# A change to a kernel

A Trainium2 kernel in raw Bass. Each change is traced through the code before it is run; then its result is given, and at the end why.

## The inputs

The reference program's inputs, by name, type and shape:

~~~text
x: float32 [16, 128, 256]
ctx_1024: float32 [16, 128, 256]
mask_Bx1xS2_ik1: int32 [16, 1, 128]
L0_ffn_in_proj_w: float32 [4, 768, 256]
L0_ffn_in_proj_b: float32 [4, 768]
L0_ffn_out_proj_w: float32 [4, 256, 256]
L0_ffn_out_proj_b: float32 [4, 256]
L0_ffn_ln1_w: float32 [4, 256]
L0_ffn_ln1_b: float32 [4, 256]
L0_ffn_lin1_w: float32 [4, 1024, 256]
L0_ffn_lin1_b: float32 [4, 1024]
L0_ffn_lin2_w: float32 [4, 256, 1024]
L0_ffn_lin2_b: float32 [4, 256]
L0_ffn_ln2_w: float32 [4, 256]
L0_ffn_ln2_b: float32 [4, 256]
L0_ffn_gate_w: float32 [4, 256]
L0_ffn_gate_b: float32 [4]
L1_xattn_Wq: float32 [256, 256]
L1_xattn_bq: float32 [256]
L1_xattn_Wk: float32 [256, 256]
L1_xattn_bk: float32 [256]
L1_xattn_Wv: float32 [256, 256]
L1_xattn_bv: float32 [256]
L1_xattn_Wo: float32 [256, 256]
L1_xattn_bo: float32 [256]
L1_ffn_index_b: int32 [512]
L1_ffn_index_t: int32 [512]
L1_ffn_sw1: float32 [128, 256]
L1_ffn_sb1: float32 [128]
L1_ffn_sw2: float32 [128, 256]
L1_ffn_sb2: float32 [128]
L1_ffn_sw3: float32 [256, 128]
L1_ffn_sb3: float32 [256]
L1_ffn_s_ln_g: float32 [128]
L1_ffn_s_ln_b: float32 [128]
L1_ffn_sg_w: float32 [1, 256]
L1_ffn_sg_b: float32 [1]
L1_ffn_eg_w: float32 [8, 256]
L1_ffn_eg_b: float32 [8]
L1_ffn_exp_bias: float32 [8]
L1_ffn_ew1: float32 [8, 128, 256]
L1_ffn_eb1: float32 [8, 128]
L1_ffn_ew2: float32 [8, 128, 256]
L1_ffn_eb2: float32 [8, 128]
L1_ffn_ew3: float32 [8, 256, 128]
L1_ffn_eb3: float32 [8, 256]
L1_ffn_sel_ln_g: float32 [128]
L1_ffn_sel_ln_b: float32 [128]
~~~

## The kernel

This version passes the check below. Parts that the changes do not touch are left out, as marked.

~~~python
import concourse.bass as bass
from concourse import mybir
from contextlib import ExitStack
B, S, D = 16, 128, 256
KC = D // 128
H, HD = 16, 16
E, TOPK = 4, 2
DFF = 1024
FC = DFF // 128
EM, HM, M = 8, 128, 512
MT = M // 128
UNITS = B * TOPK
# ... lines 13 to 17 left out
W_QKV, W_OUT, W_L1, W_L2 = 0, KC * 3 * D, KC * 4 * D, KC * 4 * D + KC * DFF
W_EXP = W_L2 + FC * D
W_ALL = E * W_EXP
WCH = W_ALL // B
W_CAUS = KC * 4 * D
# ... lines 23 to 29 left out
V_ALL = E * V_EXP
U_S12, U_S3, U_SG, U_SB, U_EG, U_EB, U_GB, U_XB = 0, 256, 512, 640, 768, 896, 1024, 1033
U_ALL = U_XB + EM
R_STAGE, R_TVEC, R_COMB = 0, 2 * TCH + 160, 2304
R_FIN = R_COMB + MT * 3 * D
# ... lines 35 to 41 stand in the diff
    ALU = mybir.AluOpType
    ACT = mybir.ActivationFunctionType
    AX = mybir.AxisListType
    ds = bass.ds
    stack = ExitStack()
    with stack:
        def sb(name, shape, dt=f32):
            return stack.enter_context(nc.sbuf_tensor(name, shape, dt))
        ps = stack.enter_context(nc.psum_tensor("ps", [128, 8, 512], f32))
        x = sb("x", [128, B * D])
# ... lines 52 to 58 stand in the diff
        gate_b = sb("gate_b", [128, E])
        ones = sb("ones", [128, 128])
        gmean = sb("gmean", [128, KC, B])
        gw = sb("gw", [128, KC, E])
# ... lines 63 to 67 left out
        qk = sb("qk", [128, 2 * D])
# ... lines 69 to 71 left out
        khm = sb("khm", [128, KC, 2, 128], bf16)
        klm = sb("klm", [128, KC, 2, 128], bf16)
# ... lines 74 to 88 left out
        xh = sb("xh", [128, KC, 128], bf16)
        xl = sb("xl", [128, KC, 128], bf16)
        h = sb("h", [128, DFF])
        hh = sb("hh", [128, FC, 128], bf16)
        hl = sb("hl", [128, FC, 128], bf16)
# ... lines 94 to 108 left out
        vc = stage[:, :, :].rearrange("p a w -> p (a w)")[:, W_CAUS:W_CAUS + 4 * D]
# ... lines 110 to 112 left out
        comb = vec[:, R_COMB:R_COMB + MT * 3 * D]
# ... lines 114 to 118 left out
        def sem(name):
            return stack.enter_context(nc.semaphore(name))
        (x_in0, x_in1, x_in2, ctx_in00, ctx_in01, ctx_in10, ctx_in11, cst_in, kst_in, mask_in, w_in0, w_in1, vec_in, b1_in, gw_in, wc_in, vc_in,
         tvec_in) = (sem(n) for n in (
# ... lines 123 to 125 left out
        cst_ready, ones_ready, vones_ready, b1_zero, b1_hi, b1_ready, w_hi_ready, w_lo_ready, wc_hi_ready, wc_ready = (
            sem(n) for n in ("cst_ready", "ones_ready", "vones_ready", "b1_zero", "b1_hi", "b1_ready", "w_hi_ready",
                             "w_lo_ready", "wc_hi_ready", "wc_ready"))
        (a_stats, a_var, a_veps, a_rstd, a_q, a_T, a_hi, a_split, a_s, a_m01, a_neg, a_sm, a_sn, a_max, a_bias,
         a_p, a_pT, a_pTs, a_pv, a_rsum, a_keep, a_x, a_gstats, a_gvar, a_gveps, a_grstd, a_g, a_gm, a_gmean) = (
            sem("a_" + n) for n in ("stats", "var", "veps", "rstd", "q", "T", "hi", "split", "s", "m01", "neg", "sm",
                                    "sn", "max", "bias", "p", "pT", "pTs", "pv", "rsum", "keep", "x", "gstats", "gvar",
                                    "gveps", "grstd", "g", "gm", "gmean"))
        g_prod, g_log, g_fill, g_dve, g_exp, g_ready = (
            sem("g_" + n) for n in ("prod", "log", "fill", "dve", "exp", "ready"))
        (y_stats, y_var, y_veps, y_rstd, y_ready, yT_psum, yT_hi, yT_ready) = (
            sem("y_" + n) for n in ("stats", "var", "veps", "rstd", "ready", "T_psum", "T_hi", "T_ready"))
        (qk_psum, v_psum, qk_sb, v_sb, qkT_psum, qkT_hi, qk_split, s_psum, m_max, m_hi, m_split, mT_psum, mT_sb, st_psum,
         pT_a, pT_b, oT_psum, oT_sb, o_row, o_rsum, o_sb, oo_psum, oo_hi, oo_split, proj_psum, ybo_ready) = (
            sem(n) for n in ("qk_psum", "v_psum", "qk_sb", "v_sb", "qkT_psum", "qkT_hi", "qk_split", "s_psum", "m_max", "m_hi",
                             "m_split", "mT_psum", "mT_sb", "st_psum", "pT_a", "pT_b", "oT_psum", "oT_sb", "o_row",
                             "o_rsum", "o_sb", "oo_psum", "oo_hi", "oo_split", "proj_psum", "ybo_ready"))
        (res1, l1_stats, l1_var, l1_veps, l1_rstd, l1_xn, l1_g, x1_ready, x1b_ready) = (
            sem(n) for n in ("res1", "l1_stats", "l1_var", "l1_veps", "l1_rstd", "l1_xn", "l1_g", "x1_ready",
                             "x1b_ready"))
        (x1T_psum, x1T_hi, x1T_split, h_a, h_b, h_sb_a, h_sb_b, hT_a, hT_b, hh_a, hh_b, hl_a, hl_b, ff_psum,
         res2, l2_stats, l2_var, l2_veps, l2_rstd, l2_xn, l2_g, y2_ready, x_acc) = (
            sem(n) for n in ("x1T_psum", "x1T_hi", "x1T_split", "h_a", "h_b", "h_sb_a", "h_sb_b", "hT_a", "hT_b",
                             "hh_a", "hh_b", "hl_a", "hl_b", "ff_psum", "res2", "l2_stats", "l2_var", "l2_veps",
                             "l2_rstd", "l2_xn", "l2_g", "y2_ready", "x_acc"))
        c_ctx, tw_in0, tw_in1, tw_hi, tw_lo, s_comb, s_shared, s_out = (
            sem("c_" + n) for n in ("ctx", "tw_in0", "tw_in1", "tw_hi", "tw_lo", "comb", "shared", "out"))
        s_stats, s_var, s_veps, s_rstd, s_y, s_yT, s_yhi, s_ysplit, s_h, s_hb, s_e, s_e1, s_r, s_a = (
            l1_stats, l1_var, l1_veps, l1_rstd, l1_xn, x1T_psum, x1T_hi, x1T_split, h_a, h_sb_a, h_b, h_sb_b, l1_g, hT_a)
        s_g, s_gst, s_gvar, s_gveps, s_grs, s_gn, s_gg, s_z, s_zT, s_zhi, s_zsplit, s_o, s_sh, s_sum = (
            hT_b, l2_stats, l2_var, l2_veps, l2_rstd, l2_xn, l2_g, y2_ready, hh_b, hh_a, hl_a, ff_psum, res2, x1_ready)
        tg_in, tb_in, idx_in, row_in, tg_hi, tg_split, d_gidx, d_sidx, d_idx, d_gather, d_gshared, d_chain, d_out = (
            sem("d_" + n) for n in ("tg_in", "tb_in", "idx_in", "row_in", "tg_hi", "tg_split", "gidx", "sidx", "idx", "gather", "gshared",
                                    "chain", "out"))
        d_xT, d_xhi, d_xsplit, d_gl, d_gb, d_ge, d_sel, d_diff, d_we, d_oT, d_oTs = (
            a_T, a_hi, a_split, a_s, a_bias, a_p, a_max, a_keep, a_pTs, a_pT, a_m01)
        d_bc, d_ohb, d_xm, d_h, d_e, d_var, d_veps, d_rstd, d_gn, d_gg, d_z, d_zT, d_zhi, d_zsplit, d_zm, d_o, d_fin = (
            a_pv, a_neg, a_gm, a_x, a_rsum, a_var, a_veps, a_rstd, a_q, a_g, a_sm, a_sn, a_gstats, a_gvar, a_grstd,
            a_gmean, a_gveps)
        C1, D1 = UNITS + 1, B + 1
# ... lines 166 to 178 left out
        ohb = w_hi[:, free:free + MT * EM * 128].rearrange("p (t e k) -> p t e k", t=MT, k=128)
        free += MT * EM * 128
        xm = w_hi[:, free:free + 2 * EM * 2 * KC * 128].rearrange("p (a e c k) -> p a e c k", a=2, e=EM, k=128)
        free += 2 * EM * 2 * KC * 128
        zm = w_hi[:, free:free + 2 * EM * 2 * 128].rearrange("p (a e c k) -> p a e c k", a=2, e=EM, k=128)
        xT = w_lo[:, T_ALL:T_ALL + MT * 2 * KC * 128].rearrange("p (t c k) -> p t c k", t=MT, k=128)
        zT = w_lo[:, T_ALL + 2048:T_ALL + 2560].rearrange("p (a c k) -> p a c k", a=2, k=128)
        ident = cst[:, C_ID:C_ID + 128]
        mask_eo = [cst[:, C_ME:C_ME + 1], cst[:, C_MO:C_MO + 1]]
        att = ps[:, 0:4, :].rearrange("p g (s k) -> p g s k", k=128)
        selb = kst[:, K_SEL:K_SEL + 512].rearrange("p (s k) -> p s k", k=128)
        causb = kst[:, K_CS:K_CS + 256].rearrange("p (s k) -> p s k", k=128)
# ... lines 191 to 197 stand in the diff
        yca_hi, yca_lo = (ycT_hi, hh), (ycT_lo, hl)
        block = stack.enter_context(nc.Block())
        @block.sync
        def _(sp):
# ... lines 202 to 206 left out
            sp.dma_start(mask_i, mask_d.broadcast_to([128, B * S])).then_inc(mask_in, 16)
# ... lines 208 to 211 left out
            sp.dma_start(kraw, kst_d).then_inc(kst_in, 16)
            sp.dma_start(x[:, 4 * D:], x_d[:, 4 * D:]).then_inc(x_in2, 16)
            sp.dma_start(idx_i[:, 0, :], ib_d).then_inc(idx_in, 16)
# ... lines 215 to 222 stand in the diff
                             vec_d[:, ds(e * V_EXP, V_EXP)].broadcast_to([128, V_EXP])).then_inc(vec_in, 16)
            def next_of_pair(i, parity, with_ctx):
                for j in range(2):
                    sp.wait_ge(w_lo_ready, i * 2 + (j + 1))
                    sp.dma_start(stage[:, j, :], w_d[:, ds(i * (2 * WCH) + (2 + j) * WCH, WCH)]).then_inc(
                        w_in1 if j else w_in0, 16)
                    if with_ctx:
                        sp.wait_ge(a_x, i * 2 + (j + 1))
                        sp.dma_start(ctx_a[parity][j], ctx_d[:, ds(i * (2 * D) + (4 + j) * D, D)]).then_inc(
                            ctx_in[parity][j], 16)
            assert E == PAIRS // 2
# ... lines 234 to 237 left out
            bias_rows(E - 1)
# ... lines 239 to 242 left out
            sp.dma_start(vc, vc_d.broadcast_to([128, 4 * D])).then_inc(vc_in, 16)
            sp.wait_ge(a_x, B)
            sp.dma_start(ctxc[:, :], ctx_d[:, 0:D]).then_inc(c_ctx, 16)
            sp.wait_ge(yT_psum, B + 1)
            sp.dma_start(ctxc[:, :], ctx_d[:, D:2 * D]).then_inc(c_ctx, 16)
            sp.wait_ge(yT_psum, B + 2)
            sp.dma_start(ctxc[:, :], ctx_d[:, 2 * D:3 * D]).then_inc(c_ctx, 16)
            sp.wait_ge(y2_ready, UNITS)
            sp.dma_start(tstage[:, 0, :], tw_d[:, 0:TCH]).then_inc(tw_in0, 16)
            sp.dma_start(tstage[:, 1, :], tw_d[:, TCH:2 * TCH]).then_inc(tw_in1, 16)
            sp.dma_start(tvec, tvec_d.broadcast_to([128, U_ALL])).then_inc(tvec_in, 16)
            sp.dma_start(tg[:, :, :], tg_d).then_inc(tg_in, 16)
            sp.dma_start(row_i[:, 0, :], ibr_d.broadcast_to([128, M])).then_inc(row_in, 16)
            sp.dma_start(row_i[:, 1, :], itr_d.broadcast_to([128, M])).then_inc(row_in, 16)
            sp.dma_start(pos, pos_d.broadcast_to([128, M])).then_inc(row_in, 16)
            def next_weights(c, j):
                sp.wait_ge(tw_lo, c - 1)
                sp.dma_start(tstage[:, j, :], tw_d[:, ds(c * TCH, TCH)]).then_inc(tw_in1 if j else tw_in0, 16)
            def next_context(b):
                sp.wait_ge(yT_psum, b + B)
                sp.dma_start(ctxc[:, :], ctx_d[:, ds(b * D, D)]).then_inc(c_ctx, 16)
            def put_tokens(b):
                sp.wait_ge(s_y, b + C1)
                sp.dma_start(comb_d[ds(b * S, S), 0:D], x[:, ds(b * D, D)]).then_inc(s_comb, 16)
                sp.dma_start(comb_d[ds(b * S, S), D:2 * D], t1[:, :]).then_inc(s_comb, 16)
            def put_shared(b):
                sp.wait_ge(s_sum, b + C1)
                sp.dma_start(shared_d[ds(b * S, S), :], acc[:, :]).then_inc(s_shared, 16)
                sp.dma_start(out[ds(b * S, S), :], fin[:, :]).then_inc(s_out, 16)
# ... lines 272 to 295 left out
            sp.wait_ge(s_shared, 16 * (B + 1))
            sp.wait_ge(s_out, 16 * (B + 1))
            sp.wait_ge(d_out, 16 * MT)
        @block.tensor
        def _(pe):
            mm = nc.tensor.matmul
            def transposed(src, bank, c0, n):
                for j in range(n):
                    last = nc.tensor.transpose(ps[:, bank, c0 + 128 * j:c0 + 128 * (j + 1)], src(j), ident)
                return last
            def split_products(dst, lhs_hi, lhs_lo, rhs_hi, rhs_lo, chunks, first=True, final=True):
                for j in range(chunks):
                    mm(dst, lhs_hi(j), rhs_hi(j), start=(first and j == 0), stop=False)
                    mm(dst, lhs_lo(j), rhs_hi(j), start=False, stop=False)
                    last = mm(dst, lhs_hi(j), rhs_lo(j), start=False, stop=(final and j == chunks - 1))
# ... lines 311 to 313 left out
            def gate_means(i):
                for j in range(2):
                    pe.wait_ge(a_g, i * 2 + (j + 1))
                    for c in range(KC):
                        last = mm(ps[:, 4 * j + 3, c:c + 1], tg2[j][:, 128 * c:128 * c + 128], ones[:, 0:1],
                                  start=True, stop=True)
                    last.then_inc(a_gm, 1)
            def pair(i, parity, gate, turn):
                n = [i * 2 + (j + 1) for j in range(2)]
                ctx = ctx_a[parity]
                for j in range(2):
# ... lines 325 to 327 left out
                    transposed(lambda c: ctx[j][:, 128 * c:128 * c + 128], 4 * j, 256, KC).then_inc(a_T, 1)
# ... lines 329 to 338 left out
                for j in range(2):
                    pe.wait_ge(a_pTs, n[j])
                    if gate is not None:
                        pe.wait_ge(a_gmean, gate * 2 + (j + 1))
# ... lines 343 to 351 left out
            for c in range(KC):
                last = mm(ps[:, 5, 0:B * E], ones[:, :], gprod[:, c, :, :].rearrange("p b e -> p (b e)"),
                          start=(c == 0), stop=(c == KC - 1))
            last.then_inc(g_log, 1)
            def dense(bank, count):
                for _ in range(count):
                    mm(ps[:, bank, :], identb[:, :], kst[:, 0:512], start=True, stop=True)
            def prep(k, with_ctx, bank=4):
                pe.wait_ge(y_ready, k + 1)
                last = transposed(lambda c: y[:, 128 * c:128 * c + 128], bank, 0, KC)
                if with_ctx:
                    pe.wait_ge(c_ctx, (k - (B - 1)) * 16)
                    last = transposed(lambda c: ctxc[:, 128 * c:128 * c + 128], bank, 256, KC)
                last.then_inc(yT_psum, 1)
            def w_of(base, wh, wl, off, stride, width):
# ... lines 367 to 372 stand in the diff
                j, part = i // 3, i % 3
                if base is None:
                    kind, c = j // KC, j % KC
                    src = c if kind == 0 else KC + c
                    dst = ps[:, 5, 0:D] if kind == 2 else ps[:, 4, D * kind:D * kind + D]
                    off, width, wh, wl = W_QKV + kind * D + c * 3 * D, D, wc_hi, wc_lo
                else:
                    kind, c = (0 if j < KC else 2), j % KC
                    src = c
                    dst = ps[:, 5, 0:D] if kind == 2 else ps[:, 4, :]
                    off, width, wh, wl = base + (W_QKV + kind * D + c * 3 * D), (D if kind == 2 else 2 * D), w_hi, w_lo
# ... lines 384 to 386 left out
                rhs = (wh, wh, wl)[part][:, ds(off, width)]
                ins = mm(dst, lhs, rhs, start=(c == 0 and part == 0), stop=(c == KC - 1 and part == 2))
# ... lines 389 to 392 left out
            def qk_transposes(n):
                pe.wait_ge(qk_sb, n + 1)
                transposed(lambda c: qk[:, 128 * c:128 * c + 128], 4, 0, 2 * KC).then_inc(qkT_psum, 1)
            def scores(n, causal):
# ... lines 397 to 401 left out
                for c in range(KC):
                    for g in range(4):
                        r = slice(32 * g, 32 * g + 32)
                        last = mm(att[:, g, 2 * c:2 * c + 2, :], qh[r, c, :], khm[r, c, :, :],
                                  start=not causal, stop=(not causal or c == KC - 1))
                last.then_inc(s_psum, 1)
# ... lines 408 to 411 left out
            def scores_T(n, causal):
# ... lines 413 to 418 left out
                for c in range(KC):
                    for s in range(2):
                        terms = ((khm, qh), (khm, ql), (klm, qh), (None, None))
                        for k, (kt, qt) in enumerate(terms):
                            for g in range(4):
# ... lines 424 to 427 left out
                                last = mm(att[:, g, 2 * c + s, :], lhs, rhs, start=(not causal and k == 0), stop=stop)
                            if 4 * (2 * c + s) + k == 15:
                                last.then_inc(st_psum, 1)
            def values(n, bank):
                pe.wait_ge(v_sb, n + 1)
                for g in range(4):
# ... lines 434 to 437 left out
                    for c in range(KC):
                        for s in range(2):
                            hd = head(g, c, s)
                            a, j = hd // 4, hd % 4
                            last = mm(ps[32 * j:32 * j + 32, bank, 128 * a:128 * a + 128], v[:, hd, :],
                                      pT[:, 4 * g + 2 * c + s, :], start=True, stop=True)
                last.then_inc(oT_psum, 1)
# ... lines 445 to 452 left out
            def out_proj(n, base):
                pe.wait_ge(oo_split, n + 1)
                w = w_of(0, wc_hi, wc_lo, W_OUT, D, D) if base is None else w_of(base, w_hi, w_lo, W_OUT, D, D)
                split_products(ps[:, 5, 0:D], lambda c: ooh[:, c, :], lambda c: ool[:, c, :], *w,
                               KC).then_inc(proj_psum, 1)
            def x1_transposes(n):
                pe.wait_ge(x1_ready, n + 1)
                transposed(lambda c: x1[:, 128 * c:128 * c + 128], 6, 0, KC).then_inc(x1T_psum, 1)
            def hidden(n, half, base, e):
                if half == 0:
# ... lines 463 to 485 stand in the diff
                if j0 == 4:
                    pe.wait_ge(hl_b, n + 1)
                last = split_products(ps[:, 7, 0:D], lambda j: hh[:, j0 + j, :], lambda j: hl[:, j0 + j, :],
                                      lambda j: w_hi[:, ds(base + (W_L2 + (j0 + j) * D), D)],
                                      lambda j: w_lo[:, ds(base + (W_L2 + (j0 + j) * D), D)],
                                      j1 - j0, first=(j0 == 0), final=(j1 == FC))
                if j1 == FC:
                    last.then_inc(ff_psum, 1)
            def expert(u):
                return pe.value_load(chosen[0:1, ds(u, 1)], min_val=0, max_val=E - 1)
# ... lines 496 to 505 left out
            def block(u, j, k, place, next_k, causal_n=False, causal_m=False):
# ... lines 507 to 509 left out
                if f is not None:
                    place(j - 1)
                if not causal_n:
                    place(j)
# ... lines 514 to 521 stand in the diff
                if f is not None:
                    hidden(f, 0, *place(j - 1))
                qk_transposes(m)
                values(n, 0)
# ... lines 526 to 534 stand in the diff
                o_transposes(n, m)
                scores(m, causal_m)
                if f is not None:
                    second(f, 0, 4, place(j - 1)[0])
# ... lines 539 to 544 left out
                    dense(6, 2)
                shift_transpose(m)
                if f is not None:
                    dense(6, 1)
# ... lines 549 to 555 stand in the diff
            place = places(u)
            for i in range(PROJ_QKV):
                projection(0, 0, place(0)[0], i)
            qk_transposes(0)
# ... lines 560 to 574 left out
            def sh_transposes(f):
                pe.wait_ge(s_y, f + C1)
                transposed(lambda c: t1[:, 128 * c:128 * c + 128], 7, 0, KC).then_inc(s_yT, 1)
            def sh_hidden(f):
                pe.wait_ge(s_ysplit, f + C1)
                split_products(ps[:, 7, 256:256 + 2 * HM], lambda c: xh[:, c, :], lambda c: xl[:, c, :],
                               *w_of(0, w_hi, w_lo, T_S12, 2 * HM, 2 * HM), KC).then_inc(s_h, 1)
            def sh_z(g):
                pe.wait_ge(s_z, g + C1)
                transposed(lambda c: h[:, 512:512 + HM], 6, 256, 1).then_inc(s_zT, 1)
            def sh_out(g):
                pe.wait_ge(s_zsplit, g + C1)
                split_products(ps[:, 6, 0:D], lambda c: hh[:, 0, :], lambda c: hl[:, 0, :],
                               *w_of(0, w_hi, w_lo, T_S3, D, D), 1).then_inc(s_o, 1)
            def block_c(b, parts, first_weights=False):
# ... lines 590 to 599 left out
                if "att" in parts:
                    if "sh2" in parts and not (isinstance(b, int) and b == 2):
                        pe.wait_ge(s_sh, b + (C1 - 3))
                    values(n, 6)
                if "sh1" in parts:
                    if first_weights:
                        pe.wait_ge(tw_lo, 2)
                        pe.wait_ge(tw_hi, 2)
# ... lines 608 to 615 left out
                if "next" in parts and "sh1" in parts:
                    pe.wait_ge(s_hb, b + (C1 - 1))
# ... lines 618 to 644 left out
            for t in range(MT):
                last = transposed(lambda c: comb[:, t * 3 * D + D + 128 * c:t * 3 * D + D + 128 * c + 128], 4 + t // 2,
# ... lines 647 to 650 left out
            for t in range(MT):
                pe.wait_ge(d_xsplit, D1 + t // 2)
                last = split_products(ps[:, 3, 16 * t:16 * t + EM + 1], lambda c: xT[:, t, c, :],
                                      lambda c: xT[:, t, KC + c, :], lambda c: tg_h[:, c, :], lambda c: tg_l[:, c, :], KC)
            last.then_inc(d_gl, 1)
            dense(0, 0)
            pe.wait_ge(d_sel, D1)
            for t in range(MT):
                last = nc.tensor.transpose(ps[0:EM, 4, 128 * t:128 * t + 128], dg[:, 7, t, 0:EM], ident)
            last.then_inc(d_oT, 1)
            pe.wait_ge(d_oTs, D1 + 1)
            pe.wait_ge(tb_in, 16)
            def choice(t):
                if t > 0:
                    pe.wait_ge(d_ohb, D1 + t - 1)
                for e in range(EM):
                    last = mm(ps[:, 6 + e // 4, 128 * (e % 4):128 * (e % 4) + 128],
                              identb[0:EM, e:e + 1].broadcast_to([EM, 128]), ohTb[:, 128 * t:128 * t + 128],
                              start=True, stop=True)
                last.then_inc(d_bc, 1)
            def chosen_products(dst, bias, t, masked, chunks, w0, stride):
                mm(dst, ohT[:, 128 * t:128 * t + 128], bias, start=True, stop=False)
                for e in range(EM):
                    for c in range(chunks):
# ... lines 675 to 677 left out
                        last = mm(dst, masked[:, e, c, :], w_lo[:, w], start=False, stop=(e == EM - 1 and c == chunks - 1))
# ... lines 679 to 698 left out
        def _(act):
            A = nc.scalar.activation
            def copy(dst, src):
                return nc.scalar.copy(dst, src)
            act.wait_ge(cst_in, 16)
            copy(identb[:, :], ident)
            def pair(i):
                n = [i * 2 + (j + 1) for j in range(2)]
                for j in range(2):
                    act.wait_ge(a_T, n[j])
                    copy(yca_hi[j][:, 0:4, :], ps[:, 4 * j, :].rearrange("p (c k) -> p c k", k=128)).then_inc(a_hi, 1)
                act.wait_ge(w_in0, i * 16 + 16)
                copy(w_hi[:, ds(i * (2 * WCH), WCH)], stage[:, 0, :]).then_inc(w_hi_ready, 1)
                for j in range(2):
                    act.wait_ge(a_bias, n[j])
                    A(ta[j][:, 0:128], ta[j][:, 128:256], ACT.Exp, bias=mx[:, 8 * j + 1:8 * j + 2], scale=SCALE_A,
                      accum_out=mx[:, 8 * j + 2:8 * j + 3]).then_inc(a_p, 1)
                for j in range(2):
                    act.wait_ge(a_pT, n[j])
                    copy(h[:, 512 + 128 * j:640 + 128 * j], ps[:, 4 * j + 2, 0:128]).then_inc(a_pTs, 1)
                act.wait_ge(w_in1, i * 16 + 16)
                copy(w_hi[:, ds(i * (2 * WCH) + WCH, WCH)], stage[:, 1, :]).then_inc(w_hi_ready, 1)
            pair(0)
            act.wait_ge(kst_in, 16)
            copy(kst[:, :], kraw).then_inc(cst_ready, 1)
# ... lines 724 to 732 stand in the diff
            act.wait_ge(g_dve, 2)
            A(gl[:, 2, :], gl[:, 1, :], ACT.Exp).then_inc(g_exp, 1)
            def prep(k, n, bank=4):
                act.wait_ge(yT_psum, k + 1)
                copy(ycT_hi[:, 0:n, :], ps[:, bank, 0:128 * n].rearrange("p (c k) -> p c k", k=128)).then_inc(yT_hi, 1)
            def qk_hi(n):
                act.wait_ge(qkT_psum, n + 1)
                copy(qh[:, :, :], ps[:, 4, 0:D].rearrange("p (c k) -> p c k", k=128))
                kk = ps[:, 4, D:2 * D].rearrange("p (c k) -> p c k", k=128)
                for s in range(2):
                    last = A(khm[:, :, s, :], kk, ACT.Copy, scale=mask_eo[s])
                last.then_inc(qkT_hi, 1)
            def shift(n):
                act.wait_ge(mT_psum, n + 1)
                copy(mT[:, :], ps[:, 4, 0:64].bitcast(bf16)).then_inc(mT_sb, 1)
            def exps(n):
                act.wait_ge(st_psum, n + 1)
                for a, done in ((0, pT_a), (1, pT_b)):
                    A(pT[:, 8 * a:8 * a + 8, :].rearrange("p h q -> p (h q)"),
                      ps[:, 2 * a:2 * a + 2, :].rearrange("p g k -> p (g k)"), ACT.Exp, scale=SCALE_H).then_inc(done, 1)
            def o_evict(n, bank=0):
                act.wait_ge(oT_psum, n + 1)
                copy(oT[:, :, :], ps[:, bank, :].rearrange("p (a q) -> p a q", q=128)).then_inc(oT_sb, 1)
            def oo(n):
                act.wait_ge(oo_psum, n + 1)
                copy(ooh[:, :, :], ps[:, 5, D:2 * D].rearrange("p (c k) -> p c k", k=128)).then_inc(oo_hi, 1)
            def x1_hi(n):
                act.wait_ge(x1T_psum, n + 1)
# ... lines 761 to 771 stand in the diff
                exps(n)
                if f is not None:
                    relu(f, 0)
                if m is not None:
                    qk_hi(m)
# ... lines 777 to 788 stand in the diff
            qk_hi(0)
            shift(0)
            block(0, 1, None, 1)
# ... lines 792 to 798 left out
            def tw(c, turn, j):
                act.wait_ge(tw_in1 if j else tw_in0, turn * 16)
                copy(w_hi[:, ds(c * TCH, TCH)], tstage[:, j, :]).then_inc(tw_hi, 1)
            def sh_y(f):
                act.wait_ge(s_yT, f + C1)
                copy(xh[:, :, :], ps[:, 7, 0:D].rearrange("p (c k) -> p c k", k=128)).then_inc(s_yhi, 1)
            def sh_e(f):
                act.wait_ge(s_hb, f + C1)
                A(de[:, 0:HM], h[:, 0:HM], ACT.Exp, scale=-1.0).then_inc(s_e, 1)
            def sh_zhi(g):
                act.wait_ge(s_zT, g + C1)
                copy(hh[:, 0, :], ps[:, 6, 256:256 + HM]).then_inc(s_zhi, 1)
# ... lines 811 to 841 left out
            copy(tg_h[:, :, :], tg[:, :, :]).then_inc(tg_hi, 1)
# ... lines 843 to 847 left out
            A(dg[:, 1, :, :], dg[:, 0, :, :], ACT.Exp, scale=-1.0).then_inc(d_ge, 1)
            act.wait_ge(d_oT, D1)
            copy(ohTb, ps[0:EM, 4, :]).then_inc(d_oTs, 1)
            copy(ohT, ps[0:EM, 4, :]).then_inc(d_oTs, 1)
            act.wait_ge(d_diff, D1)
            A(dsm[:, 4, :], dsm[:, 3, :], ACT.Exp, scale=-1.0).then_inc(d_we, 1)
            def choice(t):
                act.wait_ge(d_bc, D1 + t)
                copy(ohb[:, t, :, :], ps[:, 6:8, :].rearrange("p a (e k) -> p (a e) k", k=128)).then_inc(d_ohb, 1)
# ... lines 857 to 867 left out
        def _(dve):
            tt, ts, stt, cp = (nc.vector.tensor_tensor, nc.vector.tensor_scalar, nc.vector.scalar_tensor_tensor,
# ... lines 870 to 908 left out
            def pair(i, gate, following):
                n = [i * 2 + (j + 1) for j in range(2)]
                xb = tokens_of(i)
                for j in range(2):
                    dve.wait_ge(a_hi, n[j])
                    tt(yca_lo[j][:, 0:4, :], ps[:, 4 * j, :].rearrange("p (c k) -> p c k", k=128),
                       yca_hi[j][:, 0:4, :], ALU.subtract).then_inc(a_split, 1)
# ... lines 916 to 942 left out
                for j in range(2):
                    dve.wait_ge(a_keep, n[j])
                    dve.wait_ge(a_pv, n[j])
                    stt(xb[j], ps[:, 4 * j + 3, 0:D], mx[:, 8 * j + 4:8 * j + 5], xb[j], ALU.mult, ALU.add).then_inc(a_x, 1)
# ... lines 947 to 967 left out
            for c in range(KC):
                last = tt(gprod[:, c, :, :], gmean[:, c, :].rearrange("p (b o) -> p b o", o=1).broadcast_to([128, B, E]),
                          gw[:, c:c + 1, :].broadcast_to([128, B, E]), ALU.mult)
# ... lines 971 to 980 stand in the diff
            dve.wait_ge(g_log, 1)
            def be(k):
                return gl[:, k, :].rearrange("p (b e) -> p b e", e=E)
            def per_b(k):
                return gs[:, k, :].rearrange("p (b o) -> p b o", o=1).broadcast_to([128, B, E])
            def const_e(c0):
                return cst[:, c0:c0 + E].rearrange("p (o e) -> p o e", o=1).broadcast_to([128, B, E])
            gb = gate_b[:, :].rearrange("p (o e) -> p o e", o=1).broadcast_to([128, B, E])
            nc.vector.tensor_tensor(be(0), ps[:, 5, 0:B * E].rearrange("p (b e) -> p b e", e=E), gb, ALU.add).then_inc(g_fill, 1)
            dve.wait_ge(g_fill, 1)
            g_link(nc.vector.tensor_reduce(gs[:, 0, :], be(0), AX.X, ALU.max))
            g_link(tt(be(1), be(0), per_b(0), ALU.subtract))
# ... lines 993 to 1017 left out
            dve.wait_ge(vec_in, 16 * E)
# ... lines 1019 to 1026 left out
            def y_low(k, n, bank=4):
                dve.wait_ge(yT_hi, k + 1)
                tt(ycT_lo[:, 0:n, :], ps[:, bank, 0:128 * n].rearrange("p (c k) -> p c k", k=128), ycT_hi[:, 0:n, :],
                   ALU.subtract).then_inc(yT_ready, 1)
            def bias_qk(n, t, base):
                dve.wait_ge(qk_psum, n + 1)
                tt(qk[:, :], ps[:, 4, :], t[:, ds(base + V_QKV, 2 * D)], ALU.add).then_inc(qk_sb, 1)
            def bias_v(n, t, base):
# ... lines 1035 to 1037 left out
                tt(v[:, :, 0:HD], ps[:, 5, 0:D].rearrange("p (h d) -> p h d", d=HD),
                   t[:, ds(base + (V_QKV + 2 * D), D)].rearrange("p (h d) -> p h d", d=HD), ALU.add).then_inc(v_sb, 1)
            def qk_low(n):
# ... lines 1041 to 1043 left out
                for s in range(2):
                    last = stt(klm[:, :, s, :], kk, mask_eo[s], khm[:, :, s, :], ALU.mult, ALU.subtract)
                last.then_inc(qk_split, 1)
            def maxima(n):
# ... lines 1048 to 1054 left out
                tt(mtile[:, :, 1, :], many, mtile[:, :, 0, :], ALU.subtract).then_inc(m_split, 1)
            def o_norm(n, bank=1):
# ... lines 1057 to 1060 left out
                tt(o[:, :].rearrange("p (h d) -> p h d", d=HD), rows[:, :, 0:HD],
                   o_rs[:, :].rearrange("p (h o) -> p h o", o=1).broadcast_to([128, H, HD]), ALU.mult).then_inc(o_sb, 1)
            def o_low(n):
                dve.wait_ge(oo_hi, n + 1)
                tt(ool[:, :, :], ps[:, 5, D:2 * D].rearrange("p (c k) -> p c k", k=128), ooh[:, :, :],
                   ALU.subtract).then_inc(oo_split, 1)
            def sum1(n, slot):
# ... lines 1068 to 1071 left out
                stats(t1[:, :], 1, n, l1_stats, l1_var)
            def norm1(n):
                dve.wait_ge(l1_rstd, n + 1)
                if not isinstance(n, int) or n > 0:
                    dve.wait_ge(x1b_ready, n)
                normalized(x1[:, :], t1[:, :], 1).then_inc(l1_xn, 1)
            def x1_low(n):
                dve.wait_ge(x1T_hi, n + 1)
                tt(xl[:, :, :], ps[:, 6, 0:D].rearrange("p (c k) -> p c k", k=128), xh[:, :, :],
# ... lines 1081 to 1088 stand in the diff
                tt(t2[:, :], ps[:, 7, 0:D], x1b[:, :], ALU.add).then_inc(res2, 1)
                dve.wait_ge(res2, n + 1)
                stats(t2[:, :], 2, n, l2_stats, l2_var)
            def norm2(n):
                dve.wait_ge(l2_rstd, n + 1)
                normalized(y2[:, :], t2[:, :], 2).then_inc(l2_xn, 1)
            def add_expert(n, xb):
                dve.wait_ge(y2_ready, n + 1)
                stt(xb, y2[:, :], gate_w[:, ds(n, 1)], xb, ALU.mult, ALU.add).then_inc(x_acc, 1)
            def expert(u):
                return dve.value_load(chosen[0:1, ds(u, 1)], min_val=0, max_val=E - 1)
            def at(b):
                return x[:, ds(b * D, D)]
            def block(n, slot, m, f, add, next_k, next_x, causal_m=False):
                vm = (vc, 0) if causal_m else (vec, expert(m) * V_EXP)
# ... lines 1104 to 1131 left out
            def x3(n, b):
                dve.wait_ge(proj_psum, n + 1)
                dve.wait_ge(ybo_ready, n + 1)
                tt(at(b), ps[:, 5, 0:D], ybo[:, 0, :], ALU.add).then_inc(res1, 1)
                dve.wait_ge(res1, n + 1)
                stats(at(b), 1, n, s_stats, s_var)
            def sh_y(b):
                dve.wait_ge(s_rstd, b + C1)
                if not isinstance(b, int) or b > 0:
                    dve.wait_ge(s_comb, b * 32)
                normalized(t1[:, :], at(b), 1).then_inc(s_y, 1)
            def sh_low(f):
                dve.wait_ge(s_yhi, f + C1)
                tt(xl[:, :, :], ps[:, 7, 0:D].rearrange("p (c k) -> p c k", k=128), xh[:, :, :],
                   ALU.subtract).then_inc(s_ysplit, 1)
            def sh_bias(f):
                dve.wait_ge(s_h, f + C1)
                tt(h[:, 0:2 * HM], ps[:, 7, 256:256 + 2 * HM], tvec[:, U_S12:U_S12 + 2 * HM], ALU.add).then_inc(s_hb, 1)
            def sh_gated(f):
                dve.wait_ge(s_e, f + C1)
                ts(de[:, HM:2 * HM], de[:, 0:HM], 1.0, None, ALU.add).then_inc(s_e1, 1)
                dve.wait_ge(s_e1, f + C1)
                nc.vector.reciprocal(de[:, 0:HM], de[:, HM:2 * HM]).then_inc(s_r, 1)
                dve.wait_ge(s_r, f + C1)
                tt(h[:, 2 * HM:3 * HM], h[:, 0:HM], de[:, 0:HM], ALU.mult).then_inc(s_a, 1)
                dve.wait_ge(s_a, f + C1)
                tt(h[:, 3 * HM:4 * HM], h[:, 2 * HM:3 * HM], h[:, HM:2 * HM], ALU.mult).then_inc(s_g, 1)
                dve.wait_ge(s_g, f + C1)
                stats(h[:, 3 * HM:4 * HM], 2, f + UNITS, s_gst, s_gvar)
            def sh_gnorm(f):
                dve.wait_ge(s_grs, f + C1)
                normalized(h[:, 2 * HM:3 * HM], h[:, 3 * HM:4 * HM], 2).then_inc(s_gn, 1)
            def sh_zlow(g):
                dve.wait_ge(s_zhi, g + C1)
                tt(hl[:, 0, :], ps[:, 6, 256:256 + HM], hh[:, 0, :], ALU.subtract).then_inc(s_zsplit, 1)
            def sh_sum(g):
                dve.wait_ge(s_o, g + C1)
                dve.wait_ge(s_shared, g * 16 + 16)
                tt(acc[:, :], ps[:, 6, 0:D], tvec[:, U_S3:U_S3 + D], ALU.add).then_inc(s_sh, 1)
            def block_c(b, parts):
                n = b + UNITS
                if "prep" in parts:
                    y_stats_of(at(b + 2), b + (B + 2))
                if "next" in parts:
                    bias_qk(n + 1, vc, 0)
# ... lines 1177 to 1321 left out
            def final(t):
                shared = (t2, acc)[t % 2]
# ... lines 1324 to 1351 left out
        def _(pool):
# ... lines 1353 to 1386 left out
            def at(b):
# ... lines 1388 to 1456 left out
            def sh_sum(g):
                pool.wait_ge(s_sh, g + C1)
                pool.wait_ge(s_out, g * 16 + 16)
                tt(fin[:, :], acc[:, :], at(g), ALU.add).then_inc(s_sum, 1)
# ... lines 1461 to 1488 left out
            pool.wait_ge(s_comb, 16 * 2 * B)
# ... lines 1490 to 1493 left out
            pool.wait_ge(s_shared, 16 * (B + 1))
# ... lines 1495 to 1505 left out
            pool.wait_ge(s_out, 16 * (B + 1))
# ... lines 1507 to 1512 left out
def _consts(np):
    p = np.arange(128)
    c = np.zeros((128, C_ALL), np.float32)
    c[:, C_ID:C_ID + 128] = np.eye(128)
    c[:, C_ME] = (p % 32) < 16
    c[:, C_MO] = (p % 32) >= 16
    c[:, C_RNK4:C_RNK4 + E] = [4, 3, 2, 1]
    c[:, C_ID4:C_ID4 + E] = [0, 1, 2, 3]
    c[:, C_RNK8:C_RNK8 + EM] = [8, 7, 6, 5, 4, 3, 2, 1]
    c[:, C_M:C_M + MT] = p[:, None] + 128 * np.arange(MT)[None, :]
    c[:, C_HALF] = -0.5
    c[:, C_EPS] = EPS
    k = np.zeros((128, K_ALL), np.float32)
    for s in range(4):
# ... lines 1527 to 1534 stand in the diff
    return np.concatenate([w[128 * c:128 * (c + 1)] for c in range(n)], axis=1)
def kernel(**inputs):
    import numpy as np
    import concourse.bacc as bacc
    from concourse.bass_utils import run_bass_kernel_spmd
    a = {k: np.asarray(v) for k, v in inputs.items()}
    f0 = {k[7:]: v for k, v in a.items() if k.startswith("L0_ffn_")}
    at = {k[9:]: v for k, v in a.items() if k.startswith("L1_xattn_")}
    f1 = {k[7:]: v for k, v in a.items() if k.startswith("L1_ffn_")}
    tokens = lambda t: np.ascontiguousarray(t.transpose(1, 0, 2).reshape(S, B * D))
    cat = np.concatenate
    w = cat([cat([_chunks(np, f0["in_proj_w"][e].T), _chunks(np, f0["out_proj_w"][e].T),
                  _chunks(np, f0["lin1_w"][e].T), _chunks(np, f0["lin2_w"][e].T)], axis=1) for e in range(E)], axis=1)
    wc = cat([_chunks(np, cat([at["Wq"], at["Wk"], at["Wv"]]).T), _chunks(np, at["Wo"].T)], axis=1)
# ... lines 1549 to 1554 stand in the diff
    tvec = cat([f1["sb1"], f1["sb2"], f1["sb3"], f1["s_ln_g"], f1["s_ln_b"], f1["sel_ln_g"], f1["sel_ln_b"],
                f1["sg_b"], f1["eg_b"], f1["exp_bias"]])[None, :]
    tg = cat([f1["sg_w"], f1["eg_w"]]).T.reshape(KC, 128, EM + 1).transpose(1, 0, 2)
    tb = cat([f1["eb1"], f1["eb2"], f1["eb3"]], axis=1)
# ... lines 1559 to 1565 stand in the diff
        "ibr": f1["index_b"][None, :], "itr": f1["index_t"][None, :], "cst": cst, "kst": kst, "pos": pos,
    }
    arrays = {f"in_{k}": np.ascontiguousarray(v) for k, v in arrays.items()}
    nc = bacc.Bacc("TRN2", target_bir_lowering=False, num_devices=1)
    args = [nc.dram_tensor(k, v.shape, mybir.dt.from_np(v.dtype), kind="ExternalInput").ap() for k, v in arrays.items()]
    out = nc.dram_tensor("out", (B * S, D), mybir.dt.float32, kind="ExternalOutput").ap()
    comb = nc.dram_tensor("comb", (B * S, 2 * D), mybir.dt.float32, kind="Internal").ap()
    shared = nc.dram_tensor("shared", (B * S, D), mybir.dt.float32, kind="Internal").ap()
    encoder_kernel(nc, *args, out, comb, shared)
    r = run_bass_kernel_spmd(nc, [arrays], core_ids=[0])
    return np.asarray(r.results[0]["out"]).reshape(B, S, D)
~~~

## The check

Each version is built for the chip and then run in the instruction-level simulator with its race detector on. The run must end, and the outputs must be finite and agree with the reference within bounds. A version can fail by a data race, a semaphore race, a deadlock, NaN or inf, wrong values, a read of memory that it has not written, or a refusal by the build. The simulator fills memory that was never written with NaN and refuses most reads of bytes that still belong to an earlier tile. The race detector takes semaphore waits and drains, with what follows from them, as order. Queue order serves between TensorE's matmuls and transposes, except in the row-tile case below; on another engine it does not order a compute instruction's write after an earlier compute instruction's read, whatever the distance. It also counts as data races, when nothing orders them, two engines on one PSUM bank and 32-partition quadrant, reads included; two matmuls from different row tiles of one tiling mode into one bank and quadrant; and two Pool instructions in which different Q7 cores both read or both write the same 16 partitions, the cores being counted from each operand's start partition. A wait on an engine's compute instruction covers its earlier compute instructions. Most reads of SBUF or PSUM bytes last written under another tensor's name are refused, padding included.

## Change 1, to the kernel above

~~~diff
--- before.py
+++ after.py
@@ -35,7 +35,10 @@
 C_ID, C_ME, C_MO, C_RNK4, C_ID4, C_RNK8, C_M, C_HALF, C_EPS = 0, 128, 129, 130, 134, 138, 146, 150, 151
 C_ALL = 152
 K_SEL, K_CS, K_CT, K_ROW = 0, 512, 640, 768
-K_ALL = K_ROW + E * 128
+NROW = E + 1
+K_ALL = K_ROW + NROW
+B_QK = DFF
+B_ALL = DFF + 2 * D
 def encoder_kernel(nc, x_d, ctx_d, mask_d, w_d, wc_d, vec_d, vc_d, b1_d, gw_d, gb_d, tw_d, tvec_d, tg_d, tb_d,
                    ib_d, it_d, ibr_d, itr_d, cst_d, kst_d, pos_d, out, comb_d, shared_d):
     f32, bf16, i32 = mybir.dt.float32, mybir.dt.bfloat16, mybir.dt.int32
@@ -52,7 +55,7 @@
         w_hi = sb("w_hi", [128, W_ALL], bf16)
         w_lo = sb("w_lo", [128, W_ALL], bf16)
         vec = sb("vec", [128, V_ALL])
-        b1hl = sb("b1hl", [64, DFF], bf16)
+        b1hl = sb("b1hl", [128, B_ALL], bf16)
         cst = sb("cst", [128, C_ALL])
         identb = sb("identb", [128, 128], bf16)
         kst = sb("kst", [128, K_ALL], bf16)
@@ -191,7 +194,9 @@
         halves = cst[:, C_HALF:C_HALF + 1]
         def head(g, c, s):
             return 8 * c + 2 * g + s
-        b1f = [v[0:E, :, :].rearrange("p h k -> p (h k)"), qk[0:E, :]]
+        b1f = [(0, 512, v[0:NROW, :, :].rearrange("p h k -> p (h k)")), (512, 512, qk[0:NROW, :]),
+               (B_QK, D, khm[0:NROW, :, :, :].rearrange("p c s k -> p (c s k)").bitcast(f32)),
+               (B_QK + D, D, klm[0:NROW, :, :, :].rearrange("p c s k -> p (c s k)").bitcast(f32))]
         ya, ta, tb2, tg2 = (y, y2), (t1, o), (t2, ybo[:, 0, :]), (x1, x1b)
         ctx_a = ((ctxb[:, 0, :], ctxb[:, 1, :]), (ctxc[:, :], ybo[:, 1, :]))
         PAIRS = B // 2
@@ -215,8 +220,8 @@
             sp.dma_start(idx_i[:, 1, :], it_d).then_inc(idx_in, 16)
             sp.dma_start(gw[:, :, :], gw_d).then_inc(gw_in, 16)
             sp.dma_start(gate_b[:, :], gb_d.broadcast_to([128, E])).then_inc(gw_in, 16)
-            for half in range(2):
-                sp.dma_start(b1f[half], b1_d[:, 512 * half:512 * half + 512]).then_inc(b1_in, 16)
+            for c0, width, rows_f in b1f:
+                sp.dma_start(rows_f, b1_d[:, c0:c0 + width]).then_inc(b1_in, 16)
             sp.wait_ge(cst_ready, 1)
             def bias_rows(e):
                 sp.dma_start(vec[:, ds(e * V_EXP, V_EXP)],
@@ -367,6 +372,8 @@
                 return (lambda c: wh[:, ds(base + off + c * stride, width)],
                         lambda c: wl[:, ds(base + off + c * stride, width)])
             PROJ_QKV, PROJ_CAUSAL = 12, 18
+            def row_of(e):
+                return kst[:, ds(e + K_ROW, 1)].broadcast_to([128, 128])
             def projection(n, k, base, i):
                 if i == 0:
                     pe.wait_ge(yT_ready, k + 1)
@@ -463,23 +470,20 @@
                     pe.wait_ge(x1T_hi, n + 1)
                     if not isinstance(n, int) or n > 0:
                         pe.wait_ge(res2, n)
-                dst = ps[:, 7 - half, :]
-                def w(t, c):
-                    return t[:, ds(base + (W_L1 + 512 * half) + c * DFF, 512)]
-                mm(dst, kst[0:64, ds(e * 128 + K_ROW, 128)], b1hl[:, 512 * half:512 * half + 512],
-                   start=True, stop=False)
-                for c in range(KC):
-                    mm(dst, xh[:, c, :], w(w_hi, c), start=False, stop=False)
-                    mm(dst, xh[:, c, :], w(w_lo, c), start=False, stop=False)
+                def w(t, c, j):
+                    return t[:, ds(base + (W_L1 + 512 * half + 128 * j + c * DFF), 128)]
+                def dst(j):
+                    return ps[:, 7 - half, 128 * j:128 * j + 128]
                 if half == 0:
                     pe.wait_ge(x1T_split, n + 1)
-                for c in range(KC):
-                    last = mm(dst, xl[:, c, :], w(w_hi, c), start=False, stop=(c == KC - 1))
+                for j in range(4):
+                    b0 = 512 * half + 128 * j
+                    mm(dst(j), b1hl[:, b0:b0 + 128], row_of(e), start=True, stop=False)
+                    for c in range(KC):
+                        mm(dst(j), w(w_hi, c, j), xh[:, c, :], start=False, stop=False)
+                        mm(dst(j), w(w_hi, c, j), xl[:, c, :], start=False, stop=False)
+                        last = mm(dst(j), w(w_lo, c, j), xh[:, c, :], start=False, stop=(c == KC - 1))
                 last.then_inc(h_b if half else h_a, 1)
-            def hidden_T(n, half):
-                pe.wait_ge(h_sb_b if half else h_sb_a, n + 1)
-                transposed(lambda j: h[:, 512 * half + 128 * j:512 * half + 128 * j + 128], 7 - half, 0,
-                           4).then_inc(hT_b if half else hT_a, 1)
             def second(n, j0, j1, base):
                 if j0 == 0:
                     pe.wait_ge(hl_a, n + 1)
@@ -514,8 +518,8 @@
                 scores_T(n, causal_n)
                 for i in range(PROJ_QKV):
                     projection(m, k, m_base, i)
-                if f is not None:
-                    x1_transposes(f)
+                    if f is not None and i == 5:
+                        x1_transposes(f)
                 if causal_m:
                     for i in range(PROJ_QKV, PROJ_CAUSAL):
                         projection(m, k, None, i)
@@ -526,9 +530,6 @@
                 if f is not None:
                     hidden(f, 1, *place(j - 1))
                 o_rows(n, 1)
-                if f is not None:
-                    hidden_T(f, 0)
-                    hidden_T(f, 1)
                 if next_k is not None:
                     pe.wait_ge(qk_split, m + 1)
                     prep(next_k, isinstance(next_k, int) and next_k >= B)
@@ -549,7 +550,7 @@
             pe.wait_ge(g_ready, 1)
             pe.wait_ge(w_lo_ready, B)
             pe.wait_ge(w_hi_ready, B)
-            pe.wait_ge(b1_ready, 2)
+            pe.wait_ge(b1_ready, 4)
             pe.wait_ge(vones_ready, 2)
             prep(0, False)
             u = [0, 1, 2]
@@ -724,9 +725,10 @@
             with act.Fori(1, PAIRS) as i:
                 pair(i)
             act.wait_ge(b1_zero, 1)
-            act.wait_ge(b1_in, 32)
-            copy(b1hl[0:E, 0:512], b1f[0])
-            copy(b1hl[0:E, 512:1024], b1f[1]).then_inc(b1_hi, 1)
+            act.wait_ge(b1_in, 16 * 4)
+            for c0, width, rows_f in b1f:
+                last = copy(b1hl[0:NROW, c0:c0 + width], rows_f)
+            last.then_inc(b1_hi, 1)
             act.wait_ge(wc_in, 16)
             act.wait_ge(w_lo_ready, B)
             copy(wc_hi, wc_raw).then_inc(wc_hi_ready, 1)
@@ -761,11 +763,8 @@
                 copy(xh[:, :, :], ps[:, 6, 0:D].rearrange("p (c k) -> p c k", k=128)).then_inc(x1T_hi, 1)
             def relu(n, half):
                 act.wait_ge(h_b if half else h_a, n + 1)
-                A(h[:, 512 * half:512 * half + 512], ps[:, 7 - half, :], ACT.Relu).then_inc(h_sb_b if half else h_sb_a, 1)
-            def h_hi(n, half):
-                act.wait_ge(hT_b if half else hT_a, n + 1)
-                copy(hh[:, 4 * half:4 * half + 4, :], ps[:, 7 - half, :].rearrange("p (c k) -> p c k", k=128)).then_inc(
-                    hh_b if half else hh_a, 1)
+                A(hh[:, 4 * half:4 * half + 4, :], ps[:, 7 - half, :].rearrange("p (c k) -> p c k", k=128),
+                  ACT.Relu).then_inc(hh_b if half else hh_a, 1)
             def block(n, m, f, next_k, tiles=KC):
                 if f is not None:
                     x1_hi(f)
@@ -777,12 +776,9 @@
                 o_evict(n)
                 if f is not None:
                     relu(f, 1)
-                    h_hi(f, 0)
                 if next_k is not None:
                     prep(next_k, tiles)
                 oo(n)
-                if f is not None:
-                    h_hi(f, 1)
                 if m is not None:
                     shift(m)
             prep(0, KC)
@@ -971,10 +967,10 @@
             last.then_inc(g_prod, 1)
             nc.vector.memset(b1hl[:, :], 0.0).then_inc(b1_zero, 1)
             dve.wait_ge(b1_hi, 1)
-            for half in range(2):
-                tt(b1hl[32:32 + E, 512 * half:512 * half + 512], b1f[half], b1hl[0:E, 512 * half:512 * half + 512],
+            for c0, width, rows_f in b1f:
+                tt(b1hl[32:32 + NROW, c0:c0 + width], rows_f, b1hl[0:NROW, c0:c0 + width],
                    ALU.subtract).then_inc(b1_ready, 1)
-            dve.wait_ge(b1_ready, 2)
+            dve.wait_ge(b1_ready, 4)
             nc.vector.memset(v[:, :, :], 0.0).then_inc(vones_ready, 1)
             dve.wait_ge(vones_ready, 1)
             nc.vector.memset(v[:, :, HD:HD + 1], 1.0).then_inc(vones_ready, 1)
@@ -1081,8 +1077,8 @@
                    ALU.subtract).then_inc(x1T_split, 1)
             def h_low(n, half):
                 dve.wait_ge(hh_b if half else hh_a, n + 1)
-                tt(hl[:, 4 * half:4 * half + 4, :], ps[:, 7 - half, :].rearrange("p (c k) -> p c k", k=128),
-                   hh[:, 4 * half:4 * half + 4, :], ALU.subtract).then_inc(hl_b if half else hl_a, 1)
+                stt(hl[:, 4 * half:4 * half + 4, :], ps[:, 7 - half, :].rearrange("p (c k) -> p c k", k=128), 0.0,
+                    hh[:, 4 * half:4 * half + 4, :], ALU.max, ALU.subtract).then_inc(hl_b if half else hl_a, 1)
             def sum2(n):
                 dve.wait_ge(ff_psum, n + 1)
                 dve.wait_ge(x1b_ready, n + 1)
@@ -1527,8 +1523,8 @@
         k[:, K_SEL + 128 * s:K_SEL + 128 * (s + 1)] = ((p % 16) == 4 * (p // 32) + s)[:, None]
     k[:, K_CS:K_CS + 128] = np.where(p[None, :] > p[:, None], -1e30, 0)
     k[:, K_CT:K_CT + 128] = np.where(p[:, None] > p[None, :], -1e30, 0)
-    for e in range(E):
-        k[[e, 32 + e], K_ROW + 128 * e:K_ROW + 128 * (e + 1)] = 1
+    for e in range(NROW):
+        k[[e, 32 + e], K_ROW + e] = 1
     return c, k, np.arange(M, dtype=np.float32)[None, :]
 def _chunks(np, w):
     n = w.shape[0] // 128
@@ -1549,6 +1545,8 @@
     vec = cat([cat([f0["in_proj_b"][e], f0["out_proj_b"][e], f0["lin2_b"][e], f0["ln1_w"][e], f0["ln1_b"][e],
                     f0["ln2_w"][e], f0["ln2_b"][e]]) for e in range(E)])[None, :]
     vc = cat([at["bq"], at["bk"], at["bv"], at["bo"]])[None, :]
+    b1 = cat([cat([f0["lin1_b"], f0["in_proj_b"][:, :2 * D]], axis=1),
+              cat([np.zeros(DFF, np.float32), at["bq"], at["bk"]])[None, :]])
     e12 = cat([cat([f1["ew1"][e], f1["ew2"][e]]).T for e in range(EM)], axis=1)
     tw = cat([_chunks(np, cat([f1["sw1"], f1["sw2"]]).T), _chunks(np, f1["sw3"].T), _chunks(np, e12),
               cat([f1["ew3"][e].T for e in range(EM)], axis=1)], axis=1)
@@ -1559,7 +1557,7 @@
     cst, kst, pos = _consts(np)
     arrays = {
         "x": tokens(a["x"]), "ctx": tokens(a["ctx_1024"]), "mask": a["mask_Bx1xS2_ik1"].reshape(1, B * S),
-        "w": w, "wc": wc, "vec": vec, "vc": vc, "b1": f0["lin1_b"],
+        "w": w, "wc": wc, "vec": vec, "vc": vc, "b1": b1,
         "gw": f0["gate_w"].T.reshape(KC, 128, E).transpose(1, 0, 2), "gb": f0["gate_b"][None, :],
         "tw": tw, "tvec": tvec, "tg": tg, "tb": tb,
         "ib": f1["index_b"].reshape(MT, 128).T, "it": f1["index_t"].reshape(MT, 128).T,
~~~

### Trace

1. Hunks in order.
   - Constants: NROW = 5, K_ALL = 773 (was 1280), B_QK = 1024, B_ALL = 1536.
   - `b1hl` grows from [64, 1024] to [128, 1536] bf16.
   - `b1f` becomes four (column, width, rows) entries in v, qk, khm and klm.
   - SP issues four b1 loads on b1_in.
   - PE adds `row_of`.
   - PE `hidden` writes a transposed result in four 128-column pieces of bank 7 or 6. `hidden_T` is deleted, and with it its waits on h_sb_a/h_sb_b and its increments of hT_a/hT_b.
   - PE `block`: x1_transposes moves to just after projection i == 5, and the hidden_T calls go.
   - The b1_ready wait becomes 4.
   - ACT: the b1 wait becomes 64, with four copies. `relu` writes hh and increments hh_a/hh_b, no longer h_sb_a/h_sb_b. `h_hi` is deleted.
   - DVE: four subtractions, a b1_ready wait of 4, and h_low becomes an stt with max.
   - Host: K_ROW columns become one per row, and b1 becomes [5, 1536].

2. Space. b1hl grows by 512 * 2 = 1024 bytes per partition, and kst shrinks by 507 * 2 = 1014 bytes. The net is about 10 bytes before any rounding. The growth is small, so no sum is formed.

3. Bias staging shapes. khm is [128, 2, 2, 128] bf16, so a partition holds 512 bf16, which is 256 fp32 = D. Entries cover columns 0-511, 512-1023, 1024-1279 and 1280-1535, which is B_ALL. Host b1 has 4 rows of 1024 + 512 columns and one row of 1024 + 256 + 256, giving [5, 1536]. The widths agree.

4. Bias staging order. Four loads give b1_in = 64, and `act.wait_ge(b1_in, 16 * 4)` is the full total, so partial counts of different DMAs cannot satisfy it. DVE zeroes all 128 partitions of b1hl and signals b1_zero. ACT waits for that, writes rows 0-4, and signals b1_hi on the last copy. DVE then writes rows 32-36, reading rows 0-4. Start partitions 0 and 32 are fine: both SBUF inputs start in quadrant 0.
   Does a later writer overrun the raw rows? v is cleared after `dve.wait_ge(b1_ready, 4)`. The qh/khm writer on ACT waits for qkT_psum, which PE produces after `pe.wait_ge(b1_ready, 4)`. klm and qk are rewritten by DVE after the same count. Whether left-out lines alias khm or klm earlier is not shown. On the printed lines this closes.

5. Bias matmul. lhsT is b1hl[:, b0:b0+128], with 128 partitions by 128 columns. rhs is one kst column at 768 + e, repeated 128 times. Host sets `k[[e, 32 + e], K_ROW + e] = 1`, so out[m, q] = hi + lo of b1[e, b0 + m]. The other rows of kst column 768 + e are 0, and b1hl's remaining rows are the memset zeros, so no NaN enters. Both operands are bf16 in SBUF with the same 128 partitions.

6. Hidden product. w(t, c, j) gives W1 rows 128c.. and hidden units 512*half + 128j.., and xh[:, c, :] gives the same rows by token. The output is hidden unit by token, the layout that `second` takes from hh as lhsT. Four products of 128 columns fill 512 fp32, one bank.
   Does start=True for j = 1 spoil piece 0? The Trainium skill's PSUM page says first_mm clears the bits of the whole bank, not the data. Piece 0 received its last product before piece 1 began, so nothing is lost. The terms hi*hi, hi*lo and lo*hi are all present.

7. Bank reuse. Bank 7: hidden half 0 waits `pe.wait_ge(res2, n)`. It is then read by ACT relu, and by DVE h_low after hh_a. `second` waits hl_a before it overwrites bank 7. Bank 6: half 1 comes after the x1T_split wait, so both readers of the x1 transpose are done. It is read through hh_b and then hl_b. ACT and DVE do not meet in one bank because `dve.wait_ge(hh_b if half else hh_a, n + 1)` orders them. The position of the hl_b wait relative to dense(6, 2) lies in left-out lines. The last readers still end in hl_b as before.

8. h_low. It computes (psum max 0.0) - hh, the residue of the relu's bf16 value. It has one PSUM input and one SBUF input, and writes SBUF. Legal, and correct in value.

9. The moved transpose. For an expert projection, i = 0..5 completes Q and K in bank 4, so x1_transposes follows them. With causal_m, i = 5 ends only Q, and K runs over 6..11. Could x1_ready(f) depend on DVE work that waits for qk_psum(m)? DVE's block body at lines 1104 to 1131 is left out, so this stays undecided and carries little weight.

10. Removed increments. Before, relu incremented h_sb_a and h_sb_b once per unit, and hidden_T incremented hT_a and hT_b once per unit. UNITS = 16 * 2 = 32, so each stood at 32 at the end of the expert phase. Does anything else use these semaphores? The alias tuple maps in order: x1T_psum to s_yT, h_a to s_h, h_sb_a to s_hb, h_b to s_e, h_sb_b to s_e1, l1_g to s_r, hT_a to s_a. The next tuple begins with hT_b as s_g. So s_hb, s_e1, s_a and s_g are exactly the four whose unit increments were removed.

11. Counts in the third phase. C1 = UNITS + 1 = 33. For f = 0, DVE's sh_bias waits s_h (h_a) for 33. h_a still has 32 from units plus one from sh_hidden, so it passes. The tt then does `.then_inc(s_hb, 1)`, and s_hb goes from 0 to 1, where formerly it went from 32 to 33. ACT's sh_e(0) does `act.wait_ge(s_hb, f + C1)`, a wait for 33.
    Trips: f = 0 needs 33 and has 1; a middle trip f = 8 needs 41 and would have 9; f = 15 needs 48 and would have 16. The shortfall is 32 every time.

12. Could an unseen line supply the 32? In the passing code relu over units 0..31 gave exactly the 32 that C1 assumes, so the printed constants leave no further increment to count on. The diff changes neither C1 nor the alias tuples, and adds no increment of h_sb_a, h_sb_b, hT_a or hT_b.

13. Propagation. ACT stops at sh_e(0), so `.then_inc(s_e, 1)` never fires. DVE sh_gated(0) stops on `dve.wait_ge(s_e, f + C1)`: s_e is h_b, at 32 from units, needing 33. PE's `pe.wait_ge(s_hb, b + (C1 - 1))` also needs at least 32 and would stop. SP's final wait for s_shared = 16 * 17 is never met. s_e1, s_a and s_g carry the same shortfall behind it.

14. Weighing. Bias staging, the transposed product, the bank hand-offs and the residue all close on printed lines. The moved transpose is only a possible concern. The missing 32 increments on s_hb are certain on every schedule, and are met once the first shared-expert step begins. The forecast is that the expert phase runs through, and then ACT, DVE and PE wait for ever on the reused semaphores.

Verdict before the run: it deadlocks (chance of passing: 3 in 100).

### Result

The version deadlocked.

~~~text
DeadlockException: Deadlock detected!
simulate(): machine quiescent with 22 timeline(s) still parked — deadlock:
  core 0 I-194: parked on SemWait { wait: SyncWait { sync_type: semaphore, id: 202, ant_name: Some("l1_xn"), wait_mode: sem_ge_imm, wait_value: Some(34), wait_reg: None }, receive_overhead_ns: 0 }
  core 0 I-3891: parked on SemWait { wait: SyncWait { sync_type: semaphore, id: 211, ant_name: Some("h_sb_a"), wait_mode: sem_ge_imm, wait_value: Some(33), wait_reg: None }, receive_overhead_ns: 29 }
  core 0 I-5089: parked on SemWait { wait: SyncWait { sync_type: semaphore, id: 211, ant_name: Some("h_sb_a"), wait_mode: sem_ge_imm, wait_value: Some(33), wait_reg: None }, receive_overhead_ns: 8 }
  core 0 I-6294: parked on SemWait { wait: SyncWait { sync_type: semaphore, id: 169, ant_name: Some("y_T_hi"), wait_mode: sem_ge_imm, wait_value: Some(20), wait_reg: None }, receive_overhead_ns: 7 }
[cut]
~~~

## Trying a fix

Steps 10 and 11 found this fault: both h_sb_a waits in the message want 33, s_hb's first third-phase count, without its 32 unit increments. h_sb_b, hT_a and hT_b lack theirs too. This repair restores all four; `hidden` runs exactly once per unit and half.

~~~diff
--- before.py
+++ after.py
@@ -484,4 +484,6 @@
                         mm(dst(j), w(w_hi, c, j), xl[:, c, :], start=False, stop=False)
                         last = mm(dst(j), w(w_lo, c, j), xh[:, c, :], start=False, stop=(c == KC - 1))
+                    if j < 2:
+                        last.then_inc(((h_sb_a, hT_a), (h_sb_b, hT_b))[half][j], 1)
                 last.then_inc(h_b if half else h_a, 1)
             def second(n, j0, j1, base):
~~~

Pieces 0 and 1 of each half raise the four semaphores to 32, as piece 3 raises h_a and h_b. DVE's later increments follow its s_h wait, which covers PE's earlier instructions, so no count mixes unordered. No space or data access changes. The remaining risk is a second fault in the third phase, which the failed run did not complete, or a left-out use of these names; both weigh less than the restored counts. Chance of passing: 82 in 100.

The patched version passed the check.

The pass confirms that the restored counts close the deadlock and that no second fault stood behind it in the check; the patched version was not run on a chip. It cures the fault and gives up nothing of the change. "exactly once per unit and half" rests partly on left-out calls in lines 560 to 574. The thresholds could be lowered by UNITS instead, wherever these semaphores are waited on.

## Why change 1 failed

The deciding rule, from the code, is that a threshold must not exceed the increments that can be made before it has to pass. Before the change, `relu` and `hidden_T` supplied the units' share of C1. A chip would hang too (not run): the Trainium skill's page on debugging hangs lists unsatisfiable semaphore waits as a cause.

The trace in hindsight. The forecast of a deadlock was right; steps 10 and 11 decided it.

Step 13 is likely false in "DVE sh_gated(0) stops on `dve.wait_ge(s_e, f + C1)`": the only printed wait on yT_hi is DVE's `y_low`, and the message parks a wait for 20 there, so DVE likely never got to `sh_gated(0)`. Step 14's "ACT, DVE and PE wait for ever on the reused semaphores" likely fails for DVE likewise, since yT_hi is not among the four.

Step 9 rested on left-out lines; waits of 33 and 34 show that the expert phase ran through, and the patched version keeps the moved transpose and passes. Steps 4 and 7 also left points to unseen lines; the patched version keeps that code.

To carry over. When a change deletes a stage with its increments, follow each semaphore through its alias names into later phases, and recount every threshold that includes the deleted stage's total, here C1 = UNITS + 1.
